# Interleaving of the projection, score and output matmuls in the pipelined attention phase: TensorE order in the lead-in, body and tail, with matching ScalarE order

A Trainium2 kernel in raw Bass, reviewed for correctness before it was run.

## The reference

~~~python
import numpy as np
import jax
import jax.numpy as jnp
def _softmax(x, axis=-1):
    return jax.nn.softmax(x, axis=axis)
def _gelu(x):
    return jax.nn.gelu(x, approximate=True)
def _silu(x):
    return jax.nn.silu(x)
def _sigmoid(x):
    return jax.nn.sigmoid(x)
def _layernorm(x, axis=-1, eps=1e-05):
    m = jnp.mean(x, axis=axis, keepdims=True)
    v = jnp.var(x, axis=axis, keepdims=True)
    return (x - m) / jnp.sqrt(v + eps)
def _scatter_add(tgt, idx, src, axis=0):
    return tgt.at[idx].add(src)
def _segment_sum(src, seg, n):
    return jax.ops.segment_sum(src, seg, n)
kernel_name = 'mk_recurrent_d1_jaxref_r8_5cf872'
def setup_inputs(seed: int=0):
    np.random.seed(seed)
    _w = jnp.asarray
    def _L0_attn_setup():
        import jax, jax.numpy as jnp
        import numpy as np
        NHEADS = 16
        SCALE_BASE = 64
        GN_EPS = 1e-05
        def rotate_every_two(x):
            x1 = x[..., ::2]
            x2 = x[..., 1::2]
            return jnp.stack((-x2, x1), axis=-1).reshape(x.shape)
        def xpos_apply(x, downscale, offset=0):
            B, T, C = x.shape
            half = C // 2
            scale_vec = (jnp.arange(0, C, 2, dtype=jnp.float32) + 0.4 * C) / (1.4 * C)
            min_pos = -(T + offset) // 2
            max_pos = T + offset + min_pos
            power = jnp.arange(min_pos, max_pos, dtype=jnp.float32) / SCALE_BASE
            scale = scale_vec[None, :] ** power[:, None]
            L = scale.shape[0]
            inv_freq = 1.0 / 10000.0 ** (jnp.arange(half, dtype=jnp.float32) / half)
            sinusoid = jnp.arange(L, dtype=jnp.float32)[:, None] * inv_freq[None, :]
            sin, cos = (jnp.sin(sinusoid), jnp.cos(sinusoid))
            if L > T:
                scale, sin, cos = (scale[-T:], sin[-T:], cos[-T:])
            if downscale:
                scale = 1.0 / scale
            sin = jnp.repeat(sin * scale, 2, axis=-1)
            cos = jnp.repeat(cos * scale, 2, axis=-1)
            return x * cos + rotate_every_two(x) * sin
        def decay_mask(nheads, T):
            gamma = 1.0 - 2.0 ** (-5.0 - jnp.arange(nheads, dtype=jnp.float32))
            idx = jnp.arange(T)
            diff = idx[:, None] - idx[None, :]
            keep = diff >= 0
            m = gamma[:, None, None] ** jnp.where(keep, diff, 0).astype(jnp.float32)
            return jnp.where(keep[None, :, :], m, 0.0)
        key = jax.random.key(seed)
        ks = jax.random.split(key, 6)
        B, T, C = (2, 256, 128)
        w_std = 0.02
        return {'x': jax.random.normal(ks[0], (B, T, C), jnp.float32), 'w_qkvff': jax.random.normal(ks[1], (5 * C, C), jnp.float32) * w_std, 'w_gated': jax.random.normal(ks[2], (C, C), jnp.float32) * w_std, 'b_gated': jnp.zeros((C,), jnp.float32), 'w_proj': jax.random.normal(ks[3], (C, C), jnp.float32) * w_std, 'b_proj': jnp.zeros((C,), jnp.float32), 'gn_w': jnp.ones((C,), jnp.float32), 'gn_b': jnp.zeros((C,), jnp.float32), 'w_ff': jax.random.normal(ks[4], (C, 2 * C), jnp.float32) * w_std, 'rms_w': jnp.ones((C,), jnp.float32)}
    _L0_attn_in = _L0_attn_setup()
    def _L0_ffn_setup():
        import jax, jax.numpy as jnp
        import numpy as np
        TOP_K = 4
        N_GROUP = 4
        TOPK_GROUP = 2
        ROUTED_SCALING = 2.5
        def _route(x, gate_weight):
            scores = jax.nn.sigmoid(x @ gate_weight.T)
            T, E = scores.shape
            gs = E // N_GROUP
            top2, _ = jax.lax.top_k(scores.reshape(T, N_GROUP, gs), 2)
            group_scores = top2.sum(-1)
            _, gidx = jax.lax.top_k(group_scores, TOPK_GROUP)
            gmask = jax.nn.one_hot(gidx, N_GROUP, dtype=jnp.float32).sum(1)
            smask = jnp.repeat(gmask, gs, axis=1) > 0.5
            masked = jnp.where(smask, scores, 0.0)
            topk_idx = jax.lax.top_k(masked, TOP_K)[1]
            topk_w = jnp.take_along_axis(scores, topk_idx, axis=1)
            topk_w = topk_w / (topk_w.sum(-1, keepdims=True) + 1e-20)
            topk_w = topk_w * ROUTED_SCALING
            combine = jnp.zeros((T, E), jnp.float32).at[jnp.arange(T)[:, None], topk_idx].add(topk_w)
            return combine
        key = jax.random.key(seed)
        ks = jax.random.split(key, 6)
        B, S, H = (2, 128, 128)
        E, I, Is = (16, 64, 256)
        g = lambda k, shape, scale: jax.random.normal(k, shape, dtype=jnp.float32) * scale
        return {'hidden_states': g(ks[0], (B, S, H), 1.0), 'gate_weight': g(ks[1], (E, H), 0.02), 'expert_up': g(ks[2], (E, H, I), 0.02), 'expert_down': g(ks[3], (E, I, H), 0.02), 'shared_up': g(ks[4], (H, Is), 0.02), 'shared_down': g(ks[5], (Is, H), 0.02)}
    _L0_ffn_in = _L0_ffn_setup()
    _d = {'L0_attn_x': _L0_attn_in['x'], 'L0_attn_w_qkvff': _L0_attn_in['w_qkvff'], 'L0_attn_w_gated': _L0_attn_in['w_gated'], 'L0_attn_b_gated': _L0_attn_in['b_gated'], 'L0_attn_w_proj': _L0_attn_in['w_proj'], 'L0_attn_b_proj': _L0_attn_in['b_proj'], 'L0_attn_gn_w': _L0_attn_in['gn_w'], 'L0_attn_gn_b': _L0_attn_in['gn_b'], 'L0_attn_w_ff': _L0_attn_in['w_ff'], 'L0_attn_rms_w': _L0_attn_in['rms_w'], 'L0_ffn_gate_weight': _L0_ffn_in['gate_weight'], 'L0_ffn_expert_up': _L0_ffn_in['expert_up'], 'L0_ffn_expert_down': _L0_ffn_in['expert_down'], 'L0_ffn_shared_up': _L0_ffn_in['shared_up'], 'L0_ffn_shared_down': _L0_ffn_in['shared_down']}
    _x0 = _d['L0_attn_x']
    _d['L0_attn_x'] = jax.random.normal(jax.random.fold_in(jax.random.key(seed), 1), (16, 512, 128), dtype=_x0.dtype)
    del _x0
    return _d
def reference(L0_attn_x, L0_attn_w_qkvff, L0_attn_w_gated, L0_attn_b_gated, L0_attn_w_proj, L0_attn_b_proj, L0_attn_gn_w, L0_attn_gn_b, L0_attn_w_ff, L0_attn_rms_w, L0_ffn_gate_weight, L0_ffn_expert_up, L0_ffn_expert_down, L0_ffn_shared_up, L0_ffn_shared_down):
    def _L0_attn_ref(x, w_qkvff, w_gated, b_gated, w_proj, b_proj, gn_w, gn_b, w_ff, rms_w):
        import jax, jax.numpy as jnp
        import numpy as np
        NHEADS = 16
        SCALE_BASE = 64
        GN_EPS = 1e-05
        def rotate_every_two(x):
            x1 = x[..., ::2]
            x2 = x[..., 1::2]
            return jnp.stack((-x2, x1), axis=-1).reshape(x.shape)
        def xpos_apply(x, downscale, offset=0):
            B, T, C = x.shape
            half = C // 2
            scale_vec = (jnp.arange(0, C, 2, dtype=jnp.float32) + 0.4 * C) / (1.4 * C)
            min_pos = -(T + offset) // 2
            max_pos = T + offset + min_pos
            power = jnp.arange(min_pos, max_pos, dtype=jnp.float32) / SCALE_BASE
            scale = scale_vec[None, :] ** power[:, None]
            L = scale.shape[0]
            inv_freq = 1.0 / 10000.0 ** (jnp.arange(half, dtype=jnp.float32) / half)
            sinusoid = jnp.arange(L, dtype=jnp.float32)[:, None] * inv_freq[None, :]
            sin, cos = (jnp.sin(sinusoid), jnp.cos(sinusoid))
            if L > T:
                scale, sin, cos = (scale[-T:], sin[-T:], cos[-T:])
            if downscale:
                scale = 1.0 / scale
            sin = jnp.repeat(sin * scale, 2, axis=-1)
            cos = jnp.repeat(cos * scale, 2, axis=-1)
            return x * cos + rotate_every_two(x) * sin
        def decay_mask(nheads, T):
            gamma = 1.0 - 2.0 ** (-5.0 - jnp.arange(nheads, dtype=jnp.float32))
            idx = jnp.arange(T)
            diff = idx[:, None] - idx[None, :]
            keep = diff >= 0
            m = gamma[:, None, None] ** jnp.where(keep, diff, 0).astype(jnp.float32)
            return jnp.where(keep[None, :, :], m, 0.0)
        B, T, C = x.shape
        H = NHEADS
        hd = C // H
        nrm = jnp.sqrt(jnp.sum(x * x, axis=-1, keepdims=True)) * C ** (-0.5)
        x_ = x / jnp.maximum(nrm, 1e-08) * rms_w
        qkvff = jnp.einsum('btc,oc->bto', x_, w_qkvff)
        q, k, v, ff = jnp.split(qkvff, [C, 2 * C, 3 * C], axis=-1)
        q = xpos_apply(q, downscale=False)
        k = xpos_apply(k, downscale=True)
        q = q.reshape(B, T, H, hd).transpose(0, 2, 1, 3)
        k = k.reshape(B, T, H, hd).transpose(0, 2, 1, 3)
        v = v.reshape(B, T, H, hd).transpose(0, 2, 1, 3)
        scores = jnp.einsum('bhtd,bhsd->bhts', q, k) * hd ** (-0.5)
        scores = scores * decay_mask(H, T)[None]
        y = jnp.einsum('bhts,bhsd->bhtd', scores, v)
        yg = y.transpose(0, 2, 1, 3).reshape(B * T, H, hd)
        mu = jnp.mean(yg, axis=-1, keepdims=True)
        var = jnp.mean((yg - mu) ** 2, axis=-1, keepdims=True)
        yg = (yg - mu) / jnp.sqrt(var + GN_EPS)
        y = yg.reshape(B * T, C) * gn_w + gn_b
        y = y.reshape(B, T, C)
        y = jax.nn.silu(jnp.einsum('btc,oc->bto', x, w_gated) + b_gated) * y
        y = jnp.einsum('btc,oc->bto', y, w_proj) + b_proj
        ff_out = jnp.einsum('bte,ce->btc', jax.nn.gelu(ff, approximate=False), w_ff)
        return x + ff_out + y
    def _L0_ffn_ref(hidden_states, gate_weight, expert_up, expert_down, shared_up, shared_down):
        import jax, jax.numpy as jnp
        import numpy as np
        TOP_K = 4
        N_GROUP = 4
        TOPK_GROUP = 2
        ROUTED_SCALING = 2.5
        def _route(x, gate_weight):
            scores = jax.nn.sigmoid(x @ gate_weight.T)
            T, E = scores.shape
            gs = E // N_GROUP
            top2, _ = jax.lax.top_k(scores.reshape(T, N_GROUP, gs), 2)
            group_scores = top2.sum(-1)
            _, gidx = jax.lax.top_k(group_scores, TOPK_GROUP)
            gmask = jax.nn.one_hot(gidx, N_GROUP, dtype=jnp.float32).sum(1)
            smask = jnp.repeat(gmask, gs, axis=1) > 0.5
            masked = jnp.where(smask, scores, 0.0)
            topk_idx = jax.lax.top_k(masked, TOP_K)[1]
            topk_w = jnp.take_along_axis(scores, topk_idx, axis=1)
            topk_w = topk_w / (topk_w.sum(-1, keepdims=True) + 1e-20)
            topk_w = topk_w * ROUTED_SCALING
            combine = jnp.zeros((T, E), jnp.float32).at[jnp.arange(T)[:, None], topk_idx].add(topk_w)
            return combine
        B, S, H = hidden_states.shape
        x = hidden_states.reshape(-1, H)
        combine = _route(x.astype(jnp.float32), gate_weight)
        up = jnp.einsum('th,ehi->eti', x, expert_up)
        down = jnp.einsum('eti,eih->eth', jax.nn.silu(up), expert_down)
        moe_out = jnp.einsum('te,eth->th', combine, down)
        shared = jax.nn.silu(x @ shared_up) @ shared_down
        return (moe_out + shared).reshape(B, S, H)
    x = L0_attn_x
    xn = _layernorm(x, axis=-1)
    s = _L0_attn_ref(xn, L0_attn_w_qkvff, L0_attn_w_gated, L0_attn_b_gated, L0_attn_w_proj, L0_attn_b_proj, L0_attn_gn_w, L0_attn_gn_b, L0_attn_w_ff, L0_attn_rms_w)
    g = _silu(_L0_ffn_ref(xn, L0_ffn_gate_weight, L0_ffn_expert_up, L0_ffn_expert_down, L0_ffn_shared_up, L0_ffn_shared_down))
    x = x + s * g
    return x
_drawn_inputs = setup_inputs
def setup_inputs(seed=0):
    import zlib
    import numpy as np
    out = dict(_drawn_inputs(seed))
    spreads = {'L0_attn_b_gated': (0.0, 0.8),
     'L0_attn_b_proj': (0.0, 0.8),
     'L0_attn_gn_w': (1.0, 0.6),
     'L0_attn_gn_b': (0.0, 0.8),
     'L0_attn_rms_w': (1.0, 0.6)}
    factors = {'L0_attn_w_qkvff': 8.0,
     'L0_attn_w_gated': 8.0,
     'L0_attn_w_proj': 8.0,
     'L0_attn_w_ff': 8.0,
     'L0_ffn_gate_weight': 5.645,
     'L0_ffn_expert_up': 4.934,
     'L0_ffn_expert_down': 4.9,
     'L0_ffn_shared_up': 3.088,
     'L0_ffn_shared_down': 3.035}
    for name, (base, spread) in spreads.items():
        noise = np.random.default_rng([zlib.crc32(name.encode()), seed]).standard_normal(out[name].shape)
        drawn = base * np.exp(spread * noise) if base else spread * noise
        out[name] = jnp.asarray(drawn.astype(out[name].dtype))
    for name, factor in factors.items():
        out[name] = (out[name] * factor).astype(out[name].dtype)
    return out
~~~

## The kernel before

This version passed the check below.

Parts that the change does not touch are left out, as marked.

~~~python
from contextlib import ExitStack
import numpy as np
import concourse.bass as bass
from concourse import mybir
P = 128
ALU = mybir.AluOpType
ACT = mybir.ActivationFunctionType
AX = mybir.AxisListType.X
F32 = mybir.dt.float32
F32R = mybir.dt.float32r
F16 = mybir.dt.float16
I32 = mybir.dt.int32
HEADS = 16
HD = 8
GROUPS = 4
CHUNK = 32
T = 512
CHUNKS = T // CHUNK
TILES = T // P
LN_EPS = 1e-5
GN_EPS = 1e-5
EXPERTS = 16
TOP_K = 4
TOPK_GROUP = 2
N_GROUP = 4
ROUTED_SCALING = 2.5
Q, QS, K, KS, V, FF, GATED, SHARED, MOE = 0, 1, 2, 3, 4, 5, 7, 8, 10
N_UP = 18
RMS_BLOCKS = 7
D_MOE, D_SHARED, D_FF, D_PROJ = 0, 8, 10, 12
N_DOWN = 13
N_SPLIT = 10
SCRATCH = 15
XPARTS = 4
PARTS = ((0, 0), (0, 1), (1, 0))
ROUTE_STEPS = 15
FILLER, MARK = -1.0, -3.0
def shape_tables():
    C = P
# ... lines 40 to 69 left out
    }
    return {k: np.ascontiguousarray(v, dtype=np.float32) for k, v in out.items()}
def wait(engine, semaphore, value):
    if not isinstance(value, int) or value > 0:
        engine.wait_ge(semaphore, value)
class Shared:
    pass
def build(nc, x, w_up, w_down, w_gate, vecs, t_rope, t_state, t_carry, t_causal, t_head,
          t_router, t_ident, out):
    rows = x.shape[0]
    NB = rows // T
    NT = rows // P
    g = Shared()
    with ExitStack() as ctx, ExitStack() as early:
        def sb(name, shape, dt=F32):
            return ctx.enter_context(nc.sbuf_tensor(name, shape, dt))
        def sb_early(name, shape, dt=F32):
            return early.enter_context(nc.sbuf_tensor(name, shape, dt))
        def sem(name):
            return ctx.enter_context(nc.semaphore(name))
        g.NB, g.NT = NB, NT
        g.up = up = [sb("up_hi", [P, N_UP * P], F32R), sb("up_lo", [P, N_UP * P], F32R)]
        g.down = down = [sb("down_hi", [P, N_SPLIT * P], F32R), sb("down_lo", [P, N_SPLIT * P], F32R)]
# ... lines 93 to 113 left out
        g.banks = ctx.enter_context(nc.psum_tensor("banks", [P, 8, T], F32))
# ... lines 115 to 253 left out
def attend(nc, sem, g):
    with ExitStack() as ctx:
        attend_in(nc, sem, g, lambda name, shape, dt=F32: ctx.enter_context(nc.sbuf_tensor(name, shape, dt)))
def attend_in(nc, sem, g, sb):
    NB, banks, up, down = g.NB, g.banks, g.up, g.down_whole
    xn_all, y_all, skip_all, comb_all, y_var = g.xn_all, g.y_all, g.skip_all, g.comb_all, g.y_var
    ident, rope, vec, vexp = g.ident, g.rope, g.vec, g.vexp
    def part(at, count=1):
        return g.scratch[:, at * T:(at + count) * T]
    xn, xn_t = part(0), part(1)
    ff = part(2, 2)
    cosine, sine = part(4), part(5)
    q_t, k_t = part(6), part(7)
    k_rows, v_rows = part(8), part(9)
    probs = part(10, 4)
    u_in = xs = y_sq = part(14)
    states = sb("states", [P, T])[:, :]
    xs_t = [sb("xs_t_hi", [P, T], F32R)[:, :], sb("xs_t_lo", [P, T], F32R)[:, :]]
    q_16 = sb("q_16", [P, 2, T], F16)
    k_16 = sb("k_16", [P, 2, T], F16)
    k_heads = sb("k_heads", [P, 2, 4 * T], F16)
    SLOTS = EXPERTS + 4
    score = sb("score", [P, TILES * EXPERTS])[:, :]
    pairs = sb("pairs", [P, TILES * N_GROUP, 6])
    sums = sb("sums", [P, TILES, N_GROUP + 6])
    group_marked = sb("group_marked", [P, TILES, N_GROUP + 6])
    small = sb("small", [P, 3, TILES])
    kept = sb("kept", [P, TILES, SLOTS])
    marked = sb("marked", [P, TILES, SLOTS])
    largest = sb("largest", [P, TILES, 8])
    s_norm = sem("a_rows_normed")
    s_norm_s = sem("a_rows_rms_normed")
    s_tr = sem("a_transposed")
    s_xnt = sem("a_xn_t_ready")
    s_xst = sem("a_xs_t_ready")
    s_keep = sem("a_xn_t_kept")
    s_gate = sem("a_logits_ready")
    s_score = sem("a_gate_scores_ready")
    s_route = sem("a_route_step")
    s_filled = sem("a_fillers_set")
    s_ffup = sem("a_ff_up_done")
    s_gelu = sem("a_gelu_ready")
    s_ffdn = sem("a_ff_down_done")
    s_skip = sem("a_skip_kept")
    s_kp = sem("a_k_projected")
    s_kr = sem("a_k_rotated")
    s_kt = sem("a_k_t_ready")
    s_kp16 = sem("a_k_parts")
    s_kl16 = sem("a_k_low_part")
    s_kh = sem("a_k_heads_ready")
    s_qp = sem("a_q_projected")
    s_qr = sem("a_q_rotated")
    s_qt = sem("a_q_t_ready")
    s_qp16 = sem("a_q_high_part")
    s_ql16 = sem("a_q_low_part")
    s_vp = sem("a_v_projected")
    s_vr = sem("a_v_rows_ready")
    s_vx = sem("a_v_expanded")
    s_ktr = sem("a_k_transposed")
    s_krow = sem("a_k_rows_ready")
    s_u = sem("a_updates_done")
    s_um = sem("a_updates_masked")
    s_st = sem("a_states_ready")
    s_sc = sem("a_scores_done")
    s_p = sem("a_probs_ready")
    s_y = sem("a_y_done")
    s_yk = sem("a_y_kept")
    s_yv = sem("a_y_variances")
    s_split, s_weights, s_tables, s_zero = g.s_split, g.s_weights, g.s_tables, g.s_zero
    def split_matmul(out, block, rhs, start=True):
        for i, (a, c) in enumerate(PARTS):
            last = nc.tensor.matmul(out, up[a][:, block * P:(block + 1) * P], rhs[c],
                                    start=start and i == 0, stop=i == 2)
        return last
    with nc.Block() as block:
        @block.sync
        def _(sp):
            with sp.Fori(0, NB) as b:
                wait(sp, s_xnt, b + 1)
                wait(sp, s_norm, b + 1)
                sp.dma_start(xn_all[:, bass.ds(b * T, T)], xn_t).then_inc(s_keep, 16)
            sp.wait_ge(s_keep, 16 * NB)
        @block.tensor
        def _(pe):
            pe.wait_ge(s_split, 3)
            pe.wait_ge(s_weights, 32)
            pe.wait_ge(s_tables, 48)
            def transposes(b):
                wait(pe, s_norm, b + 1)
                wait(pe, s_qr, 2 * b)
                for j in range(TILES):
                    nc.tensor.transpose(banks[:, 4, j * P:(j + 1) * P], xn[:, j * P:(j + 1) * P], ident[:, :])
                wait(pe, s_norm_s, b + 1)
                for j in range(TILES):
                    last = nc.tensor.transpose(banks[:, 5, j * P:(j + 1) * P], xs[:, j * P:(j + 1) * P], ident[:, :])
                last.then_inc(s_tr, 1)
            def feed_forward_up(b):
                wait(pe, s_xst, 2 * b + 2)
                wait(pe, s_krow, b)
                wait(pe, s_vr, b)
                for k in range(2):
                    split_matmul(banks[:, 6 + k, :], FF + k, xs_t).then_inc(s_ffup, 1)
            def project_k(b):
                wait(pe, s_xnt, b + 1)
                split_matmul(banks[:, 4, :], K, xs_t)
                split_matmul(banks[:, 5, :], KS, xs_t).then_inc(s_kp, 1)
            def feed_forward_down(b):
                for k in range(2):
                    last = nc.tensor.matmul(banks[:, 6, :], down[:, k * P:(k + 1) * P],
                                            ff[:, k * T:(k + 1) * T], start=k == 0, stop=k == 1)
                last.then_inc(s_ffdn, 1)
            def gate(b):
                wait(pe, s_gelu, 2 * b + 2)
                for j in range(TILES):
                    last = nc.tensor.matmul(banks[:, 7, j * EXPERTS:(j + 1) * EXPERTS], xn_t[:, j * P:(j + 1) * P],
                                            g.gate_w[:, :], start=True, stop=True)
                last.then_inc(s_gate, 1)
            def project_q(b):
                wait(pe, s_kr, 2 * b + 2)
                split_matmul(banks[:, 4, :], Q, xs_t)
                split_matmul(banks[:, 5, :], QS, xs_t).then_inc(s_qp, 1)
            def project_v(b):
                wait(pe, s_score, b + 1)
                for j in range(TILES):
                    for i, (a, c) in enumerate(PARTS):
                        last = nc.tensor.matmul(banks[:, 7, j * P:(j + 1) * P], xs_t[a][:, j * P:(j + 1) * P],
                                                up[c][:, V * P:(V + 1) * P], start=i == 0, stop=i == 2)
                last.then_inc(s_vp, 1)
            def k_by_rows(b):
                wait(pe, s_kt, b + 1)
                wait(pe, s_skip, b + 1)
                for j in range(TILES):
                    last = nc.tensor.transpose(banks[:, 6, j * P:(j + 1) * P], k_t[:, j * P:(j + 1) * P], ident[:, :])
                last.then_inc(s_ktr, 1)
            def wait_for_state_updates(b):
                wait(pe, s_krow, b + 1)
                wait(pe, s_vr, b + 1)
                wait(pe, s_yk, 2 * b)
            def state_updates(b):
                for j in range(TILES):
                    for c in range(4):
                        for h in range(GROUPS):
                            rows = slice(32 * c, 32 * c + 32)
                            cols = slice(j * P + 32 * h, j * P + 32 * h + 32)
                            last = nc.tensor.matmul(banks[32 * h:32 * h + 32, c, 32 * j:32 * j + 32],
                                                    k_rows[rows, cols], v_rows[rows, cols], start=True, stop=True)
                last.then_inc(s_u, 1)
            def scores(b, groups):
                wait(pe, s_kh, b + 1)
                wait(pe, s_qp16, b + 1)
                wait(pe, s_ql16, b + 1)
                wait(pe, s_um, b + 1)
                for h in groups:
                    for n in range(CHUNKS):
                        rows, cols = slice(32 * h, 32 * h + 32), slice(CHUNK * n, CHUNK * n + CHUNK)
                        for i, (a, c) in enumerate(PARTS):
                            last = nc.tensor.matmul(banks[:, h, cols], k_heads[rows, a, n * P:(n + 1) * P],
                                                    q_16[rows, c, cols], start=i == 0, stop=i == 2)
                    last.then_inc(s_sc, 1)
            def outputs_of_chunks(b, groups):
                wait(pe, s_st, b + 1)
                wait(pe, s_vx, b + 1)
                for h in groups:
                    wait(pe, s_p, 4 * b + h + 1)
                    for n in range(CHUNKS):
                        j, c = n // 4, n % 4
                        nc.tensor.matmul(banks[32 * c:32 * c + 32, h, 32 * j:32 * j + 32],
                                         probs[:, h * T + CHUNK * n:h * T + CHUNK * n + CHUNK],
                                         vexp[:, n * P + 32 * h:n * P + 32 * h + 32],
                                         start=j == 0, stop=n == 0, skip_group_check=True)
            def outputs_of_states(b):
                st = states.rearrange("p (e n) -> p e n", n=CHUNKS)
                for n in range(1, CHUNKS):
                    j, c = n // 4, n % 4
                    for h in range(GROUPS):
                        rows = slice(32 * h, 32 * h + 32)
                        last = nc.tensor.matmul(banks[32 * c:32 * c + 32, h, 32 * j:32 * j + 32],
                                                q_t[rows, CHUNK * n:CHUNK * n + CHUNK], st[rows, :, n - 1],
                                                start=False, stop=True, skip_group_check=True)
                last.then_inc(s_y, 1)
            transposes(0)
            feed_forward_up(0)
            project_k(0)
            gate(0)
            feed_forward_down(0)
            project_q(0)
            project_v(0)
            k_by_rows(0)
            transposes(1)
            def body(b, last=False):
                wait_for_state_updates(b)
                feed_forward_up(b + 1)
                state_updates(b)
                project_k(b + 1)
                scores(b, (0, 1))
                gate(b + 1)
                scores(b, (2,))
                feed_forward_down(b + 1)
                scores(b, (3,))
                outputs_of_chunks(b, (0, 1))
                project_q(b + 1)
                outputs_of_chunks(b, (2, 3))
                project_v(b + 1)
                if not last:
                    transposes(b + 2)
                k_by_rows(b + 1)
                outputs_of_states(b)
            body(0)
            with pe.Fori(1, NB - 2) as b:
                body(b)
            body(NB - 2, True)
            wait_for_state_updates(NB - 1)
            nc.tensor.transpose(banks[:, 5, 0:P], xn[:, 0:P], ident[:, :])
            state_updates(NB - 1)
            scores(NB - 1, range(GROUPS))
            outputs_of_chunks(NB - 1, range(GROUPS))
            outputs_of_states(NB - 1)
        @block.scalar
        def _(act):
            vx = vexp[:, :].rearrange("p (j c g h e) -> p j c g h e", j=TILES, c=4, g=GROUPS, h=4)
            vr = v_rows.rearrange("p (j g h e) -> p j g h e", j=TILES, g=GROUPS, h=4)
            def norm_s(b):
                wait(act, s_norm, b + 1)
                wait(act, s_tr, b)
                wait(act, s_st, b - 1)
                for j in range(TILES):
                    last = nc.scalar.activation(xs[:, j * P:(j + 1) * P], xn[:, j * P:(j + 1) * P], ACT.Copy,
                                                scale=g.row_rms[:, bass.ds(b * TILES + j, 1)])
                last.then_inc(s_norm_s, 1)
            def x_by_channels(b):
                wait(act, s_tr, b + 1)
                wait(act, s_keep, b * 16)
                wait(act, s_gate, b)
                wait(act, s_skip, b)
                wait(act, s_vp, b)
                nc.scalar.copy(xs_t[0], banks[:, 5, :]).then_inc(s_xst, 1)
                nc.scalar.copy(xn_t, banks[:, 4, :]).then_inc(s_xnt, 1)
            def gelu(b):
                wait(act, s_ffdn, b)
                for k in range(2):
                    wait(act, s_ffup, 2 * b + k + 1)
                    nc.scalar.activation(ff[:, k * T:(k + 1) * T], banks[:, 6 + k, :], ACT.Gelu).then_inc(s_gelu, 1)
            def gate_scores(b):
                wait(act, s_gate, b + 1)
                wait(act, s_route, b * ROUTE_STEPS)
                nc.scalar.activation(score, banks[:, 7, 0:TILES * EXPERTS], ACT.Sigmoid).then_inc(s_score, 1)
            def high_part_k(b):
                wait(act, s_kt, b + 1)
                wait(act, s_kh, b)
                nc.scalar.copy(k_16[:, 0, :], k_t).then_inc(s_kp16, 1)
            def high_part_q(b):
                wait(act, s_qt, b + 1)
                wait(act, s_sc, 4 * b)
                nc.scalar.copy(q_16[:, 0, :], q_t).then_inc(s_qp16, 1)
            def rows_of_v(b):
                wait(act, s_vp, b + 1)
                wait(act, s_u, b)
                nc.scalar.copy(v_rows, banks[:, 7, :]).then_inc(s_vr, 1)
            def rows_of_k(b):
                wait(act, s_ktr, b + 1)
                wait(act, s_u, b)
                nc.scalar.copy(k_rows, banks[:, 6, :]).then_inc(s_krow, 1)
            def expand_v(b):
                wait(act, s_vr, b + 1)
                wait(act, s_y, b)
                for h in range(4):
                    for c in range(4):
                        last = nc.scalar.copy(vx[32 * h:32 * h + 32, :, c, :, h, :], vr[32 * c:32 * c + 32, :, :, h, :])
                last.then_inc(s_vx, 1)
            def keep_y(b, last=False):
                wait(act, s_y, b + 1)
                y_b = banks[:, 0:4, 0:P].rearrange("p g (j e) -> p j g e", j=TILES)
                nc.scalar.copy(y_all[:, bass.ds(b * T, T)].rearrange("p (j g e) -> p j g e", j=TILES, g=GROUPS),
                               y_b).then_inc(s_yk, 1)
                wait(act, s_tr, NB if last else b + 3)
                nc.scalar.activation(y_sq.rearrange("p (j g e) -> p j g e", j=TILES, g=GROUPS),
                                     y_b, ACT.Square).then_inc(s_yk, 1)
            act.wait_ge(s_zero, 1)
            norm_s(0)
            x_by_channels(0)
            gelu(0)
            gate_scores(0)
            high_part_k(0)
            high_part_q(0)
            rows_of_v(0)
            rows_of_k(0)
            norm_s(1)
            x_by_channels(1)
            def body(b, last=False):
                expand_v(b)
                gelu(b + 1)
                gate_scores(b + 1)
                high_part_k(b + 1)
                if not last:
                    norm_s(b + 2)
                rows_of_v(b + 1)
                if not last:
                    x_by_channels(b + 2)
                rows_of_k(b + 1)
                high_part_q(b + 1)
                keep_y(b, last)
            body(0)
            with act.Fori(1, NB - 2) as b:
                body(b)
            body(NB - 2, True)
            expand_v(NB - 1)
            keep_y(NB - 1, True)
        @block.vector
        def _(dve):
            row_mean, row_rstd = g.row_mean, g.row_rstd
            def norm_rows(b):
                wait(dve, s_tr, b)
                for j in range(TILES):
                    tile = xn_all[:, bass.ds(b * T + j * P, P)]
                    mean = row_mean[:, bass.ds(b * TILES + j, 1)]
                    last = nc.vector.tensor_scalar(xn[:, j * P:(j + 1) * P], tile, mean,
                                                   row_rstd[:, bass.ds(b * TILES + j, 1)], ALU.subtract, ALU.mult)
                last.then_inc(s_norm, 1)
            def split_x(b):
                wait(dve, s_xst, 2 * b + 1)
                nc.vector.tensor_tensor(xs_t[1], banks[:, 5, :], xs_t[0].bitcast(F32), ALU.subtract).then_inc(s_xst, 1)
            def rotate(b, s_projected, s_rotated, at):
                wait(dve, s_projected, b + 1)
                if at == 0:
                    wait(dve, s_kt, b + 1)
                else:
                    wait(dve, s_qt, b)
                nc.vector.tensor_tensor(cosine, banks[:, 4, :], rope[:, at, :], ALU.mult).then_inc(s_rotated, 1)
                nc.vector.tensor_tensor(sine, banks[:, 5, :], rope[:, at + 1, :], ALU.mult).then_inc(s_rotated, 1)
            def expand_k(b):
                wait(dve, s_kp16, b + 1)
                wait(dve, s_kl16, b + 1)
                wait(dve, s_sc, 4 * b)
                heads = k_heads[:, :, :].rearrange("p w (n h s) -> p (w n) h s", h=4, s=CHUNK)
                k_chunks = k_16[:, :, :].rearrange("p w (n s) -> p (w n) s", s=CHUNK)
                for h in range(4):
                    last = nc.vector.tensor_scalar(heads[:, :, h, :], k_chunks, g.head_of[:, h:h + 1], None, ALU.mult)
                last.then_inc(s_kh, 1)
            def keep_skip(b):
                wait(dve, s_ffdn, b + 1)
                wait(dve, s_xnt, b + 1)
                nc.vector.scalar_tensor_tensor(skip_all[:, bass.ds(b * T, T)], banks[:, 6, :], vec[:, 4:5], xn_t,
                                               ALU.add, ALU.add).then_inc(s_skip, 1)
            def carry_states(b):
                wait(dve, s_u, b + 1)
                wait(dve, s_st, b)
                wait(dve, s_yv, b)
                nc.vector.tensor_tensor(u_in.rearrange("p (e j c) -> p j c e", e=32, j=TILES),
                                        banks[:, 0:4, 0:P].rearrange("p c (j e) -> p j c e", j=TILES),
                                        g.state_mask[:, :].unsqueeze(1).unsqueeze(1).broadcast_to([P, TILES, 4, 32]),
                                        ALU.mult).then_inc(s_um, 1)
                wait(dve, s_um, b + 1)
                wait(dve, s_y, b)
                nc.vector.tensor_tensor_scan(states, g.carry[:, :], u_in, 0.0, ALU.mult, ALU.add).then_inc(s_st, 1)
            def mask_scores(b, groups):
                for h in groups:
                    wait(dve, s_sc, 4 * b + h + 1)
                    wait(dve, s_y, b)
                    nc.vector.tensor_tensor(probs[:, h * T:(h + 1) * T].rearrange("p (n t) -> p n t", t=CHUNK),
                                            banks[:, h, :].rearrange("p (n t) -> p n t", t=CHUNK),
                                            g.causal[:, :].unsqueeze(1).broadcast_to([P, CHUNKS, CHUNK]),
                                            ALU.mult).then_inc(s_p, 1)
            def variances(b):
                wait(dve, s_yk, 2 * b + 2)
                nc.vector.tensor_reduce(y_var[:, bass.ds(b * (TILES * HEADS), TILES * HEADS)],
                                        y_sq.rearrange("p (h e) -> p h e", e=HD), AX, ALU.add).then_inc(s_yv, 1)
            def choose_experts(b, steps, part):
                def step(instruction):
                    instruction.then_inc(s_route, 1)
                    steps[0] += 1
                    dve.wait_ge(s_route, b * ROUTE_STEPS + steps[0])
                total, inverse, tiny = (small[:, i, :] for i in range(3))
                def mark(values, marked, width, count):
                    nc.vector.memset(tiny, 1e-20)
                    for j in range(TILES):
                        last = nc.vector.max(largest[:, j, :], values[:, j, 0:width])
                    step(last)
                    step(nc.vector.memset(largest[:, :, count:8], FILLER))
                    nc.vector.memset(tiny, 1e-20)
                    for j in range(TILES):
                        last = nc.vector.match_replace(marked[:, j, :], largest[:, j, :], values[:, j, :], MARK)
                    step(last)
                if part == 0:
                    wait(dve, s_score, b + 1)
                    s4 = score.rearrange("p (g e) -> p g e", e=4)
                    nc.vector.tensor_tensor(pairs[:, :, 0:3], s4[:, :, 0:3], s4[:, :, 1:4], ALU.add)
                    nc.vector.tensor_tensor(pairs[:, :, 3:5], s4[:, :, 0:2], s4[:, :, 2:4], ALU.add)
                    step(nc.vector.tensor_tensor(pairs[:, :, 5:6], s4[:, :, 0:1], s4[:, :, 3:4], ALU.add))
                    step(nc.vector.tensor_reduce(sums[:, :, 0:N_GROUP],
                                                 pairs[:, :, :].rearrange("p (t g) e -> p t g e", g=N_GROUP), AX, ALU.max))
                    mark(sums, group_marked, 8, TOPK_GROUP)
                    step(nc.vector.tensor_scalar(sums[:, :, 0:N_GROUP], group_marked[:, :, 0:N_GROUP],
                                                 MARK / 2 + FILLER / 2, None, ALU.is_lt))
                    step(nc.vector.tensor_tensor(kept[:, :, 0:EXPERTS].rearrange("p t (g e) -> p t g e", e=4),
                                                 score.rearrange("p (t g e) -> p t g e", g=N_GROUP, e=4),
                                                 sums[:, :, 0:N_GROUP].unsqueeze(3).broadcast_to([P, TILES, N_GROUP, 4]),
                                                 ALU.mult))
                else:
                    mark(kept, marked, EXPERTS, TOP_K)
                    chosen = kept[:, :, 0:EXPERTS]
# ... lines 654 to 668 left out
            dve.wait_ge(s_filled, 2)
            rotate(0, s_kp, s_kr, 2)
            keep_skip(0)
            rotate(0, s_qp, s_qr, 0)
            expand_k(0)
            steps = [0]
# ... lines 675 to 677 left out
            split_x(1)
            def body(b, last=False):
                steps = [0]
                carry_states(b)
                mask_scores(b, (0, 1))
                rotate(b + 1, s_kp, s_kr, 2)
                if not last:
                    norm_rows(b + 2)
                mask_scores(b, (2,))
                choose_experts(b + 1, steps, 0)
                mask_scores(b, (3,))
                keep_skip(b + 1)
                rotate(b + 1, s_qp, s_qr, 0)
                expand_k(b + 1)
                if not last:
                    split_x(b + 2)
                choose_experts(b + 1, steps, 1)
                variances(b)
            body(0)
            with dve.Fori(1, NB - 2) as b:
                body(b)
            body(NB - 2, True)
            carry_states(NB - 1)
            mask_scores(NB - 1, range(GROUPS))
            variances(NB - 1)
        @block.gpsimd
        def _(pool):
            def sum_k(b):
                wait(pool, s_kr, 2 * b + 2)
                wait(pool, s_ktr, b)
                wait(pool, s_kl16, b)
# ... lines 709 to 712 left out
            def sum_q(b):
                wait(pool, s_qr, 2 * b + 2)
                wait(pool, s_y, b)
                nc.gpsimd.tensor_tensor(q_t, cosine, sine, ALU.add).then_inc(s_qt, 1)
                wait(pool, s_qp16, b + 1)
# ... lines 718 to 721 left out
            sum_q(0)
            with pool.Fori(1, NB) as b:
                sum_k(b)
                sum_q(b)
def combine(nc, sem, g):
    with ExitStack() as ctx:
        combine_in(nc, sem, g, lambda name, shape, dt=F32: ctx.enter_context(nc.sbuf_tensor(name, shape, dt)))
def combine_in(nc, sem, g, sb):
    NB, banks, up, down, router = g.NB, g.banks, g.up, g.down, g.router
    xn_all, y_all, skip_all = g.xn_all, g.y_all, g.skip_all
    comb_all, y_std, vec, ident = g.comb_all, g.y_var, g.vec, g.ident
    x_rows, out_rows = g.x_rows, g.out_rows
    def buffers(name, count, dt=F32):
        return [sb(f"{name}{i}", [P, T], dt)[:, :] for i in range(count)]
    x_t = buffers("x_t", 2, F32R)
    comb_t = sb("comb_t", [P, T], F32R)[:, :]
# ... lines 738 to 744 left out
    N_MOE, N_SH = 8, 2
    N_BLK = N_MOE + N_SH
    U, B, O, G, YT, CT = 0, 2, 4, 5, 6, 7
# ... lines 748 to 775 left out
    def sequences(engine, body, end=None):
        body(0, True)
        body(1, False)
        with engine.Fori(2, NB) as b:
            body(b, False)
        if end is not None:
            end(NB - 1)
    with nc.Block() as block:
        @block.sync
        def _(sp):
            def body(b, first):
                if not first:
                    wait(sp, s_res, b)
                sp.dma_start(x_in.rearrange("p (j c) -> p j c", c=P), x_rows[:, bass.ds(b * TILES, TILES), :]
# ... lines 790 to 792 left out
        def _(pool):
# ... lines 794 to 802 left out
            def body(b, first):
# ... lines 804 to 806 left out
                wait(pool, s_yt, b + 1)
                if not first:
                    wait(pool, s_pr, b)
                nc.gpsimd.tensor_tensor(y_gated, gated, y_t, ALU.mult).then_inc(s_yg, 1)
                for k in range(2, N_BLK):
                    low_part(b, k)
                    if k == 5 and not first:
                        store(b - 1)
            sequences(pool, body, store)
            pool.wait_ge(s_out, 16 * NB)
        @block.tensor
        def _(pe):
            pe.wait_ge(s_zero, 1)
            def by_rows(b):
# ... lines 821 to 823 left out
                last.then_inc(s_bt, 1)
            def split_matmul(out, block, rhs):
                for i, (a, c) in enumerate(PARTS):
                    last = nc.tensor.matmul(out, up[a][:, block * P:(block + 1) * P], rhs[c], start=i == 0, stop=i == 2)
                return last
            def block_up(b, k):
                wait(pe, s_silu, b * N_BLK + k - 1)
                split_matmul(banks[:, U + k % 2, :], SHARED + k, x_t).then_inc(s_up, 1)
            def spread(b, first, m):
                if not (first and m < 2):
                    wait(pe, s_h, b * N_MOE + m - 1)
                nc.tensor.matmul(banks[:, B + m % 2, :], router[:, m * P:(m + 1) * P], comb_t,
                                 start=True, stop=True).then_inc(s_bc, 1)
            def block_down(b, k):
                wait(pe, s_lo, b * N_BLK + k + 1)
                at = D_SHARED + k if k < N_SH else D_MOE + k - N_SH
                rhs = (hidden_hi[k % 5], hidden_lo[k % 5])
                for i, (a, c) in enumerate(PARTS):
# ... lines 842 to 846 left out
            def body(b, first):
                wait(pe, s_xhi, b + 1)
                wait(pe, s_xlo, b + 1)
                block_up(b, 0)
                if not first:
                    block_down(b - 1, N_BLK - 2)
                block_up(b, 1)
                wait(pe, s_cp, 2 * b + 2)
                if not first:
                    wait(pe, s_res, b - 1)
                for j in range(TILES):
                    last = nc.tensor.transpose(banks[0:2 * EXPERTS, CT, j * P:(j + 1) * P],
                                               comb_parts[:, j * 2 * EXPERTS:(j + 1) * 2 * EXPERTS], ident[:, :])
                last.then_inc(s_ct, 1)
                if not first:
                    last_blocks(b - 1)
                    wait(pe, s_tot, b)
                split_matmul(banks[:, G, :], GATED, x_t).then_inc(s_gp, 1)
                block_up(b, 2)
                wait(pe, s_ctr, b + 1)
                spread(b, first, 0)
                wait(pe, s_yn, b + 1)
                if not first:
                    wait(pe, s_yt, b)
                for j in range(TILES):
# ... lines 872 to 874 left out
                spread(b, first, 1)
                if not first:
                    wait(pe, s_g, b)
                block_down(b, 0)
                if not first:
                    by_rows(b - 1)
                for k in range(4, N_BLK):
# ... lines 882 to 884 left out
                    if k == 7:
                        wait(pe, s_yg, b + 1)
                        nc.tensor.matmul(banks[:, G, :], g.down_whole[:, 2 * P:3 * P], y_gated,
                                         start=True, stop=True).then_inc(s_pr, 1)
                block_down(b, N_BLK - 3)
            def end(b):
# ... lines 891 to 895 left out
        def _(act):
            nc.scalar.activation(y_std[:, :], y_std[:, :], ACT.Sqrt, bias=g.eps[:, 0:1], scale=1.0 / HD).then_inc(s_std, 1)
            def block_silu(b, first, k):
                wait(act, s_up, b * N_BLK + k + 1)
                if k < N_SH:
                    wait(act, s_lo, b * N_BLK + k - 1)
                    nc.scalar.activation(hidden[k % 2], banks[:, U + k % 2, :], ACT.Silu).then_inc(s_silu, 1)
                else:
                    m = k - N_SH
                    if not (first and m < 2):
                        wait(act, s_h, b * N_MOE + m - 1)
                    nc.scalar.activation(act_out[m % 2], banks[:, U + k % 2, :], ACT.Silu).then_inc(s_silu, 1)
            def high_part(b, k):
                if k < N_SH:
                    wait(act, s_silu, b * N_BLK + k + 1)
                else:
                    wait(act, s_h, b * N_MOE + k - N_SH + 1)
                wait(act, s_dn, b * N_BLK + k - 4)
# ... lines 914 to 918 left out
            def body(b, first):
                wait(act, s_up, b * N_BLK)
                wait(act, s_gp, b)
                nc.scalar.copy(x_t[0], xn_all[:, bass.ds(b * T, T)]).then_inc(s_xhi, 1)
                if not first:
                    high_part(b - 1, N_BLK - 1)
                block_silu(b, first, 0)
# ... lines 926 to 930 left out
                high_part(b, 1)
                if not first:
                    silu_of_sum(b - 1)
                wait(act, s_gp, b + 1)
# ... lines 935 to 947 left out
        def _(dve):
# ... lines 949 to 961 left out
            def body(b, first):
# ... lines 963 to 975 left out
                nc.vector.tensor_tensor(yn.rearrange("p (h e) -> p h e", e=HD),
                                        y_all[:, bass.ds(b * T, T)].rearrange("p (h e) -> p h e", e=HD),
                                        y_rstd.unsqueeze(2).broadcast_to([P, TILES * HEADS, HD]), ALU.mult).then_inc(s_yn, 1)
                if not first:
                    multiply(b - 1)
                for m in range(N_MOE):
# ... lines 982 to 985 left out
                    nc.vector.tensor_tensor(hidden[k % 2], act_out[m % 2], banks[:, B + m % 2, :],
                                            ALU.mult).then_inc(s_h, 1)
                    if m == 2 and not first:
                        residual(b - 1)
                    if m == 6:
# ... lines 991 to 998 left out
def kernel(**inputs):
# ... lines 1000 to 1004 left out
    C = 128
# ... lines 1006 to 1016 left out
    arrays = {k: _np.ascontiguousarray(v) for k, v in arrays.items()}
    nc = _bacc.Bacc("TRN2", target_bir_lowering=False, num_devices=1)
    args = [nc.dram_tensor(k, v.shape, _mybir.dt.from_np(v.dtype), kind="ExternalInput").ap() for k, v in arrays.items()]
    out = nc.dram_tensor("out", arrays["x"].shape, _mybir.dt.from_np(_np.dtype("float32")), kind="ExternalOutput").ap()
    build(nc, *args, out)
    r = _run(nc, [arrays], core_ids=[0])
    return r.results[0]["out"].reshape(x.shape)
~~~

## The change

The change breaks the attention phase's long TensorE stretches into smaller pieces, so that independent matmuls fill the time in which a neighbour waits for VectorE or ScalarE. The two feed-forward blocks, the two K blocks and the two Q blocks become separately placed calls. The state contributions are split by head group and issued as soon as their chunk outputs exist, so `s_y` rises before the next transposes. ScalarE accordingly keeps y before it makes the high part of the next q.

~~~diff
--- before.py
+++ after.py
@@ -346,18 +346,19 @@
                 wait(pe, s_norm_s, b + 1)
                 for j in range(TILES):
                     last = nc.tensor.transpose(banks[:, 5, j * P:(j + 1) * P], xs[:, j * P:(j + 1) * P], ident[:, :])
                 last.then_inc(s_tr, 1)
-            def feed_forward_up(b):
+            def feed_forward_up(b, k):
                 wait(pe, s_xst, 2 * b + 2)
                 wait(pe, s_krow, b)
                 wait(pe, s_vr, b)
-                for k in range(2):
-                    split_matmul(banks[:, 6 + k, :], FF + k, xs_t).then_inc(s_ffup, 1)
-            def project_k(b):
-                wait(pe, s_xnt, b + 1)
-                split_matmul(banks[:, 4, :], K, xs_t)
-                split_matmul(banks[:, 5, :], KS, xs_t).then_inc(s_kp, 1)
+                split_matmul(banks[:, 6 + k, :], FF + k, xs_t).then_inc(s_ffup, 1)
+            def project_k(b, swapped):
+                if not swapped:
+                    wait(pe, s_xnt, b + 1)
+                    split_matmul(banks[:, 4, :], K, xs_t)
+                else:
+                    split_matmul(banks[:, 5, :], KS, xs_t).then_inc(s_kp, 1)
             def feed_forward_down(b):
                 for k in range(2):
                     last = nc.tensor.matmul(banks[:, 6, :], down[:, k * P:(k + 1) * P],
                                             ff[:, k * T:(k + 1) * T], start=k == 0, stop=k == 1)
@@ -367,12 +368,14 @@
                 for j in range(TILES):
                     last = nc.tensor.matmul(banks[:, 7, j * EXPERTS:(j + 1) * EXPERTS], xn_t[:, j * P:(j + 1) * P],
                                             g.gate_w[:, :], start=True, stop=True)
                 last.then_inc(s_gate, 1)
-            def project_q(b):
-                wait(pe, s_kr, 2 * b + 2)
-                split_matmul(banks[:, 4, :], Q, xs_t)
-                split_matmul(banks[:, 5, :], QS, xs_t).then_inc(s_qp, 1)
+            def project_q(b, swapped):
+                if not swapped:
+                    wait(pe, s_kr, 2 * b + 2)
+                    split_matmul(banks[:, 4, :], Q, xs_t)
+                else:
+                    split_matmul(banks[:, 5, :], QS, xs_t).then_inc(s_qp, 1)
             def project_v(b):
                 wait(pe, s_score, b + 1)
                 for j in range(TILES):
                     for i, (a, c) in enumerate(PARTS):
@@ -420,55 +423,64 @@
                         nc.tensor.matmul(banks[32 * c:32 * c + 32, h, 32 * j:32 * j + 32],
                                          probs[:, h * T + CHUNK * n:h * T + CHUNK * n + CHUNK],
                                          vexp[:, n * P + 32 * h:n * P + 32 * h + 32],
                                          start=j == 0, stop=n == 0, skip_group_check=True)
-            def outputs_of_states(b):
+            def outputs_of_states(b, groups):
                 st = states.rearrange("p (e n) -> p e n", n=CHUNKS)
                 for n in range(1, CHUNKS):
                     j, c = n // 4, n % 4
-                    for h in range(GROUPS):
+                    for h in groups:
                         rows = slice(32 * h, 32 * h + 32)
                         last = nc.tensor.matmul(banks[32 * c:32 * c + 32, h, 32 * j:32 * j + 32],
                                                 q_t[rows, CHUNK * n:CHUNK * n + CHUNK], st[rows, :, n - 1],
                                                 start=False, stop=True, skip_group_check=True)
-                last.then_inc(s_y, 1)
+                return last
             transposes(0)
-            feed_forward_up(0)
-            project_k(0)
+            feed_forward_up(0, 0)
+            feed_forward_up(0, 1)
+            project_k(0, False)
+            project_k(0, True)
             gate(0)
             feed_forward_down(0)
-            project_q(0)
+            project_q(0, False)
+            project_q(0, True)
             project_v(0)
+            transposes(1)
             k_by_rows(0)
-            transposes(1)
             def body(b, last=False):
                 wait_for_state_updates(b)
-                feed_forward_up(b + 1)
+                feed_forward_up(b + 1, 0)
                 state_updates(b)
-                project_k(b + 1)
-                scores(b, (0, 1))
+                feed_forward_up(b + 1, 1)
+                project_k(b + 1, False)
+                scores(b, (0,))
+                project_k(b + 1, True)
+                scores(b, (1,))
                 gate(b + 1)
                 scores(b, (2,))
                 feed_forward_down(b + 1)
                 scores(b, (3,))
                 outputs_of_chunks(b, (0, 1))
-                project_q(b + 1)
+                project_q(b + 1, False)
+                outputs_of_states(b, (0, 1))
+                project_q(b + 1, True)
                 outputs_of_chunks(b, (2, 3))
                 project_v(b + 1)
+                outputs_of_states(b, (2, 3)).then_inc(s_y, 1)
                 if not last:
                     transposes(b + 2)
                 k_by_rows(b + 1)
-                outputs_of_states(b)
             body(0)
             with pe.Fori(1, NB - 2) as b:
                 body(b)
             body(NB - 2, True)
             wait_for_state_updates(NB - 1)
+            pe.wait_ge(s_qr, 2 * NB)
             nc.tensor.transpose(banks[:, 5, 0:P], xn[:, 0:P], ident[:, :])
             state_updates(NB - 1)
             scores(NB - 1, range(GROUPS))
             outputs_of_chunks(NB - 1, range(GROUPS))
-            outputs_of_states(NB - 1)
+            outputs_of_states(NB - 1, range(GROUPS)).then_inc(s_y, 1)
         @block.scalar
         def _(act):
             vx = vexp[:, :].rearrange("p (j c g h e) -> p j c g h e", j=TILES, c=4, g=GROUPS, h=4)
             vr = v_rows.rearrange("p (j g h e) -> p j g h e", j=TILES, g=GROUPS, h=4)
@@ -549,10 +561,10 @@
                 rows_of_v(b + 1)
                 if not last:
                     x_by_channels(b + 2)
                 rows_of_k(b + 1)
+                keep_y(b, last)
                 high_part_q(b + 1)
-                keep_y(b, last)
             body(0)
             with act.Fori(1, NB - 2) as b:
                 body(b)
             body(NB - 2, True)
~~~

## The check

The check is the build for the chip, then a run in the instruction-level simulator with its race detector on. The run must end, and the outputs must be finite and agree with the reference within bounds. The ways it can end:

A. it passes
B. a data race: two accesses to the same memory (SBUF, PSUM or DRAM) that nothing orders, a PSUM bank conflict among them
C. a semaphore race: a wait that different increments can meet, or an increment or clear that is not ordered with a wait and can change what the wait sees
D. deadlock or hang: instructions wait on each other for ever, whether the build finds the cycle, the simulator stops, or the run times out
E. NaN or inf turns up in an output or on the way
F. wrong values: finite, but they differ from the reference by more than the check allows
G. a read of memory that was never written or still holds another tile's data, or an access out of bounds
H. the build refuses the kernel: no space, an operand or instruction that the hardware rules do not allow, or a check of the builder such as low-precision accumulation
I. the chip stops the program with an error

## The review, before the run

**Order of waits in the lead-in (least trusted).** TensorE now runs `project_v(0)`, `transposes(1)`, `k_by_rows(0)`. Previously `k_by_rows(0)` came first.

`transposes(1)` waits for `s_norm` 2 and `s_qr` 2, fills bank 4, then meets `wait(pe, s_norm_s, b + 1)`, which is `s_norm_s >= 2`. The only producer of `s_norm_s` is `norm_s` on ScalarE. The second increment therefore comes from `norm_s(1)`.

The diff does not touch ScalarE's lead-in, which ends `rows_of_v(0)`, `rows_of_k(0)`, `norm_s(1)`, `x_by_channels(1)`. `rows_of_k(0)` starts with `wait(act, s_ktr, b + 1)`, which is `s_ktr >= 1`. Only `k_by_rows(0)` can supply that, and it now stands behind `transposes(1)` in TensorE's stream.

At that point `s_norm_s` is 1 and `s_ktr` is 0. TensorE needs ScalarE to pass `rows_of_k(0)`, and ScalarE needs TensorE to pass `transposes(1)`. Both streams are in order and no other engine increments either semaphore, so the cycle is closed.

ScalarE does reach that wait:
- `gate_scores(0)` gets `s_gate` 1.
- `high_part_q(0)` gets `s_qt` 1 from `sum_q(0)`.
- `rows_of_v(0)` gets `s_vp` 1 from `project_v(0)`.

The body does not have this cycle. There ScalarE runs `norm_s(b + 2)` before `rows_of_k(b + 1)`, which matches TensorE's `transposes(b + 2)` before `k_by_rows(b + 1)`. The lead-in's ScalarE order is the reverse, and the old TensorE lead-in agreed with it.

**Other places checked.**

- Banks 6 and 7: `feed_forward_up(b + 1, k)` repeats the waits on `s_krow` and `s_vr`. `state_updates(b)` between the halves touches only banks 0–3. `s_ffup` still rises twice per sequence, in order.
- Banks 4 and 5: the K halves are covered by `s_xnt` for bank 4 and by `s_xst` at `2 * b + 2` for bank 5. The Q halves are both behind `wait(pe, s_kr, 2 * b + 2)` in the first half. The `s_kp` and `s_qp` increments sit on the later block, so they cover both.
- Banks 0–3: `outputs_of_chunks` starts each bank and quadrant with `start=j == 0`. `outputs_of_states` follows with `start=False`. The calls placed between them start groups only in other banks, so the accumulate bits survive.
- `q_t`: `sum_q(b + 1)` waits for `s_y` at `b + 1`, and that increment is on the last state matmul of groups 2 and 3. All of TensorE's reads of the old `q_t` precede it in TensorE order.
- `states` and `probs`: the next scan and masks wait for the same `s_y`, which still rises once per sequence.
- `xs`, `u_in` and `y_sq` share one buffer. The square still waits for `s_tr` at `b + 3`, `norm_s` for `s_st`, and `carry_states` for `s_yv`.
- `keep_y` before `high_part_q`: `s_y` at `b + 1` and `s_tr` at `b + 3` do not depend on the new q's high part, so this swap adds no cycle.
- Tail: `pe.wait_ge(s_qr, 2 * NB)` protects bank 5 before the dummy transpose. Both increments of the last sequence's q rotation supply it.
- Shapes, dtypes and arithmetic are unchanged. Each split function is called for both halves everywhere, so no block is lost.
- Nothing before the blocked point looks racy. `transposes(1)` writes bank 4 only after `s_qr` 2, and bank 5 is not reached.

The steady state looks sound, but the program does not get to it.

Chances: A 2%, B 1%, C 1%, D 94%, E 0.5%, F 0.5%, G 0.5%, H 0.4%, I 0.1%.

Forecast: D

## The result

The version deadlocked.

~~~text
DeadlockException: Deadlock detected!
simulate(): machine quiescent with 19 timeline(s) still parked — deadlock:
  core 0 I-2552: parked on SemWait { wait: SyncWait { sync_type: semaphore, id: 152, ant_name: Some("a_k_transposed"), wait_mode: sem_ge_imm, wait_value: Some(1), wait_reg: None }, receive_overhead_ns: 8 }
  core 0 I-2554: parked on DeviceAcquire { device: Engine { engine: Activation, component: WAIT_STAGE }, role: OTHER, parts: DeviceParts { mask: 65535, mode: 0 } }
  core 0 I-2880: parked on SemWait { wait: SyncWait { sync_type: semaphore, id: 128, ant_name: Some("a_xs_t_ready"), wait_mode: sem_ge_imm, wait_value: Some(3), wait_reg: None }, receive_overhead_ns: 7 }
  core 0 I-2882: parked on DeviceAcquire { device: Engine { engine: DVE, component: WAIT_STAGE }, role: OTHER, parts: DeviceParts { mask: 65535, mode: 0 } }
  core 0 I-2884: parked on DeviceAcquire { device: Engine { engine: DVE, component: WAIT_STAGE }, role: OTHER, parts: DeviceParts { mask: 65535, mode: 0 } }
  core 0 I-2886: parked on DeviceAcquire { device: Engine { engine: DVE, component: WAIT_STAGE }, role: OTHER, parts: DeviceParts { mask: 65535, mode: 0 } }
  core 0 I-2888: parked on DeviceAcquire { device: Engine { engine: DVE, component: WAIT_STAGE }, role: OTHER, parts: DeviceParts { mask: 65535, mode: 0 } }
  core 0 I-2890: parked on DeviceAcquire { device: Engine { engine: DVE, component: WAIT_STAGE }, role: OTHER, parts: DeviceParts { mask: 65535, mode: 0 } }
  core 0 I-3332: parked on SemWait { wait: SyncWait { sync_type: semaphore, id: 139, ant_name: Some("a_k_rotated"), wait_mode: sem_ge_reg, wait_value: None, wait_reg: Some("Pool_tmp_3328") }, receive_overhead_ns: 8 }
  core 0 I-619: parked on SemWait { wait: SyncWait { sync_type: semaphore, id: 127, ant_name: Some("a_xn_t_ready"), wait_mode: sem_ge_reg, wait_value: None, wait_reg: Some("SP_tmp_616") }, receive_overhead_ns: 0 }
  core 0 I-694: parked on DeviceAcquire { device: Engine { engine: PE, component: WAIT_STAGE }, role: OTHER, parts: DeviceParts { mask: 65535, mode: 0 } }
  core 0 I-694: parked on SemWait { wait: SyncWait { sync_type: semaphore, id: 125, ant_name: Some("a_rows_rms_normed"), wait_mode: sem_ge_imm, wait_value: Some(2), wait_reg: None }, receive_overhead_ns: 29 }
  core 0 I-695: parked on DeviceAcquire { device: Engine { engine: PE, component: WAIT_STAGE }, role: OTHER, parts: DeviceParts { mask: 65535, mode: 0 } }
  core 0 I-696: parked on DeviceAcquire { device: Engine { engine: PE, component: WAIT_STAGE }, role: OTHER, parts: DeviceParts { mask: 65535, mode: 0 } }
[cut]
~~~

## The repair

A later version passed the same check. Against the failing version:

~~~diff
--- before.py
+++ after.py
@@ -438,20 +438,20 @@
             feed_forward_up(0, 0)
             feed_forward_up(0, 1)
             project_k(0, False)
             project_k(0, True)
             gate(0)
             feed_forward_down(0)
             project_q(0, False)
             project_q(0, True)
             project_v(0)
+            k_by_rows(0)
             transposes(1)
-            k_by_rows(0)
             def body(b, last=False):
                 wait_for_state_updates(b)
                 feed_forward_up(b + 1, 0)
                 state_updates(b)
                 feed_forward_up(b + 1, 1)
                 project_k(b + 1, False)
                 scores(b, (0,))
                 project_k(b + 1, True)
                 scores(b, (1,))
~~~

## Why

The fault is an inverted pair of calls in TensorE's lead-in. In code order, that stream now reads:

- `project_v(0)`
- `transposes(1)`, which holds `wait(pe, s_norm_s, b + 1)`, here `s_norm_s >= 2`
- `k_by_rows(0)`, which ends in `last.then_inc(s_ktr, 1)`

ScalarE's lead-in was not changed. In code order, it reads:

- `rows_of_v(0)`
- `rows_of_k(0)`, which starts with `wait(act, s_ktr, b + 1)`, here `s_ktr >= 1`
- `norm_s(1)`, which ends in `last.then_inc(s_norm_s, 1)`
- `x_by_channels(1)`

`norm_s(0)` has left `s_norm_s` at 1, and `s_ktr` is 0. TensorE stops inside `transposes(1)`, ahead of `k_by_rows(0)`, the call that brings `s_ktr` to 1. ScalarE stops at the head of `rows_of_k(0)`, ahead of the only call that can bring `s_norm_s` to 2. Each engine is waiting for an instruction that stands behind the other's wait.

The tool shows both ends. I-694 is parked on `a_rows_rms_normed` with wait value 2, which is TensorE's wait. I-2552 is parked on `a_k_transposed` with wait value 1, which is ScalarE's. TensorE's earlier waits in `transposes(1)`, on `s_norm` and `s_qr`, must already have been met.

The other semaphore waits shown are consequences:

- I-2880 waits for `a_xs_t_ready` to reach 3. That is `split_x(1)`, where 2·1 + 1 = 3. The third increment comes from `x_by_channels(1)`, behind `rows_of_k(0)`.
- I-619 waits on `a_xn_t_ready`, which SyncE needs for the second sequence and which `x_by_channels(1)` also supplies.
- I-3332 waits on `a_k_rotated` in the GpSimd loop. `rotate(1, s_kp, s_kr, 2)` needs the second K projection, which TensorE has not reached.

The lines parked on `WAIT_STAGE` fit instructions queued behind these waits, except that I-694 is itself listed both ways.

The old TensorE lead-in had `k_by_rows(0)` first, in step with ScalarE. The body is different: there ScalarE puts `norm_s(b + 2)` before `rows_of_k(b + 1)`, so TensorE's `transposes(b + 2)` before `k_by_rows(b + 1)` fits.

The repair moves `k_by_rows(0)` back above `transposes(1)`. `s_ktr` then reaches 1, `rows_of_k(0)` runs, and `norm_s(1)` brings `s_norm_s` to 2. `transposes(1)` can then finish. No wait is removed or weakened, so this is a cure and does not just quiet the check.

Everything else in the change stays in the version that passed: the split feed-forward, K and Q calls, the split `outputs_of_states`, the earlier `keep_y`, and `pe.wait_ge(s_qr, 2 * NB)`. None of these caused the deadlock.

Moving ScalarE's `norm_s(1)` ahead of `rows_of_k(0)` should break the cycle too (not run). The message is cut, so the remaining parked entries are not known. The evidence also does not settle whether the interleaving makes the kernel faster.

## On a chip

The chip should hang as well, and the execute would end in a timeout. The code puts the two waits in a cycle, and the Trainium skill, on its page "Debugging Trainium Hangs", lists an unsatisfiable set of semaphore waits as a cause of hangs. No run on a chip is shown.

## The review in hindsight

The review was right, and the deciding step was to compare the two lead-ins call by call, including the one that the diff leaves alone. It noted that ScalarE "ends `rows_of_v(0)`, `rows_of_k(0)`, `norm_s(1)`, `x_by_channels(1)`", and put numbers on the cycle: "`s_norm_s` is 1 and `s_ktr` is 0". The tool names the same two semaphores with the same awaited values, 2 and 1.

It also listed three of the increments by which ScalarE arrives at `rows_of_k(0)`, which supports that the cycle is reached and not just possible. It explained why the same swap is harmless in the body, where ScalarE's order is different.

Its judgement that "The steady state looks sound" was reading only at the time. The repaired version keeps the steady state unchanged and passed, which bears it out for this check.

## What to carry to other kernels

When calls are reordered on one engine of a hand-synchronised pipeline, write the matching order of every engine that exchanges semaphores with it, and look for two waits that each stand ahead of the other's increment. Do this separately for the lead-in, the body and the tail. An order that fits the body can deadlock the lead-in, because the partner engine may run its calls in a different order there.
